# A change to a kernel

A Trainium2 kernel in raw Bass. Each change is traced through the code before it is run; then its result is given, and at the end why.

## The inputs

From the reference program:

~~~python
kernel_name = 'mk_adaln_d1_jaxref_r2_3463e7'
_drawn_inputs = setup_inputs
def setup_inputs(seed: int=0):
    np.random.seed(seed)
    _w = jnp.asarray
    def _L0_attn_setup():
        import jax, jax.numpy as jnp
        import numpy as np
        D_MODEL = 512
        N_HEAD = 16
        SEG = 128
        HEAD_DIM = D_MODEL // N_HEAD
        SCALE = 1.0 / HEAD_DIM ** 0.5
        key = jax.random.key(seed)
        ks = jax.random.split(key, 9)
        B, L, D = (4, 2048, D_MODEL)
        s = 1.0 / np.sqrt(D)
        x = jax.random.normal(ks[0], (B, L, D), dtype=jnp.float32)
        Wq = jax.random.uniform(ks[1], (D, D), jnp.float32, -s, s)
        bq = jax.random.uniform(ks[2], (D,), jnp.float32, -s, s)
        Wk = jax.random.uniform(ks[3], (D, D), jnp.float32, -s, s)
        bk = jax.random.uniform(ks[4], (D,), jnp.float32, -s, s)
        Wv = jax.random.uniform(ks[5], (D, D), jnp.float32, -s, s)
        bv = jax.random.uniform(ks[6], (D,), jnp.float32, -s, s)
        Wo = jax.random.uniform(ks[7], (D, D), jnp.float32, -s, s)
        bo = jax.random.uniform(ks[8], (D,), jnp.float32, -s, s)
        return {'x': x, 'Wq': Wq, 'bq': bq, 'Wk': Wk, 'bk': bk, 'Wv': Wv, 'bv': bv, 'Wo': Wo, 'bo': bo}
    _L0_attn_in = _L0_attn_setup()
    def _L0_ffn_setup():
        import jax, jax.numpy as jnp
        import numpy as np
        B, S, D, H, E = (8, 1024, 512, 2048, 16)
        key = jax.random.key(seed)
        ks = jax.random.split(key, 4)
        sd = 1.0 / np.sqrt(D).astype(np.float32)
        sh = 1.0 / np.sqrt(H).astype(np.float32)
        return {'x': jax.random.normal(ks[0], (B, S, D), jnp.float32), 'Wg': jax.random.normal(ks[1], (D, E), jnp.float32) * sd, 'bg': jnp.zeros((E,), jnp.float32), 'W1': jax.random.normal(ks[2], (E, D, H), jnp.float32) * sd, 'b1': jnp.zeros((E, H), jnp.float32), 'W2': jax.random.normal(ks[3], (E, H, D), jnp.float32) * sh, 'b2': jnp.zeros((E, D), jnp.float32)}
    _L0_ffn_in = _L0_ffn_setup()
    _L0_c = _w((lambda *s: np.random.randn(*s).astype(np.float32) * 0.05)(4, 512))
    _L0_wmod = _w((lambda *s: np.random.randn(*s).astype(np.float32) * 0.05)(512, 6 * 512) * 512 ** (-0.5))
    _d = {'L0_attn_x': _L0_attn_in['x'], 'L0_attn_Wq': _L0_attn_in['Wq'], 'L0_attn_bq': _L0_attn_in['bq'], 'L0_attn_Wk': _L0_attn_in['Wk'], 'L0_attn_bk': _L0_attn_in['bk'], 'L0_attn_Wv': _L0_attn_in['Wv'], 'L0_attn_bv': _L0_attn_in['bv'], 'L0_attn_Wo': _L0_attn_in['Wo'], 'L0_attn_bo': _L0_attn_in['bo'], 'L0_ffn_Wg': _L0_ffn_in['Wg'], 'L0_ffn_bg': _L0_ffn_in['bg'], 'L0_ffn_W1': _L0_ffn_in['W1'], 'L0_ffn_b1': _L0_ffn_in['b1'], 'L0_ffn_W2': _L0_ffn_in['W2'], 'L0_ffn_b2': _L0_ffn_in['b2'], 'L0_c': _L0_c, 'L0_wmod': _L0_wmod}
    _x0 = _d['L0_attn_x']
    _d['L0_attn_x'] = jax.random.normal(jax.random.fold_in(jax.random.key(seed), 1), (4, 2048, 512), dtype=_x0.dtype)
    del _x0
    return _d
def setup_inputs(seed=0):
    import zlib
    import numpy as np
    out = dict(_drawn_inputs(seed))
    spreads = {'L0_ffn_bg': (0.0, 0.466), 'L0_ffn_b1': (0.0, 0.8), 'L0_ffn_b2': (0.0, 0.8)}
    factors = {'L0_attn_bq': 25.503, 'L0_attn_bk': 64.0, 'L0_attn_bv': 6.748, 'L0_attn_bo': 7.74}
    for name, (base, spread) in spreads.items():
        noise = np.random.default_rng([zlib.crc32(name.encode()), seed]).standard_normal(out[name].shape)
        drawn = base * np.exp(spread * noise) if base else spread * noise
        out[name] = jnp.asarray(drawn.astype(out[name].dtype))
    for name, factor in factors.items():
        out[name] = (out[name] * factor).astype(out[name].dtype)
    return out
~~~

## The kernel

This version passes the check below. Parts that the changes do not touch are left out, as marked.

~~~python
from contextlib import ExitStack
import concourse.bass as bass
from concourse import mybir
F32 = mybir.dt.float32
F32R = mybir.dt.float32r
BF16 = mybir.dt.bfloat16
I32 = mybir.dt.int32
ACT = mybir.ActivationFunctionType
ALU = mybir.AluOpType
AX_X = mybir.AxisListType.X
P = 128
GS = 4
ROWS = GS * P
# ... lines 14 to 20 left out
SA, CA, GA, SB, CB, GB, VC = range(7)
class Group:
    def __init__(self, half, par):
        self.half, self.par, self.n = half, par, half * 2 + par
    def plus(self, k):
        q = self.par + k
        return Group(self.half + q // 2, q % 2)
def build_block(nc, x, wq, bq, wk, bk, wv, bv, wo, bo, wg, bg, w1, b1, w2, b2, cond, wmod, out):
    NBATCH, L, D = x.shape
    T = NBATCH * L
    KC = D // P
    NG = T // ROWS
# ... lines 33 to 35 left out
    H = w1.shape[2]
# ... lines 37 to 39 left out
    HC = HB // P
    assert D == 512 and ROWS == 512 and CAP == ROWS and KC == 4 and HC == 4 and NSEG == 64 and NB % 2 == 0
    x_rows = x.rearrange("b l d -> (b l) d")
    out_rows = out.rearrange("b l d -> (b l) d")
    mod_dram = nc.dram_tensor("mod_rows", (NBATCH, 7, D), F32, kind="Internal").ap()
    qc_dram = nc.dram_tensor("query_consts", (NBATCH, 1), F32, kind="Internal").ap()
# ... lines 46 to 74 left out
    ident = keep("ident", [P, P], F32)
# ... lines 76 to 105 left out
    sb_col, cb_col = sc_t, bk_cols
    q_const = keep("q_const", [P, 4], F32)
# ... lines 108 to 117 left out
    first_sel, first_pick, tile_no, slot_no, place, first_key, first_tab, first_f = over(
# ... lines 119 to 127 left out
    xr = over(r_xr, ("xr0", full, F32), ("xr1", full, F32))
    gt, = over(r_gt, ("gt", full, F32))
    u_hi, u_lo = over(r_u, ("u_hi", full, F32R), ("u_lo", full, F32R))
    h2 = over(r_h2, ("h2_0", full, F32), ("h2_1", full, F32))
    h2t, = over(r_h2t, ("h2t", full, F32))
# ... lines 133 to 136 left out
    ga_tab, cb_tab, sb_tab, vc_tab = over(r_tab, *((f"{k}_tab", batch_rows, F32) for k in ("ga", "cb", "sb", "vc")))
# ... lines 138 to 149 left out
    modr, sc_rows = over(r_h2, ("modr", [NBATCH, 7, D], F32), ("sc_rows", [NBATCH, D], F32))
# ... lines 151 to 162 left out
    raw = over(r_raw0, ("raw0", full, F32)) + over(r_xa, ("raw1", full, F32), ("raw2", full, F32)) \
        + over(r_ht, ("raw3", full, F32))
    w1_hi, w1_lo, w2_hi, w2_lo = [None] * 2, [None] * 2, [None] * 2, [None] * 2
    w1_hi[0], w1_lo[0] = over(r_m, ("w1_hi0", full, F32R), ("w1_lo0", full, F32R))
    w1_hi[1], w1_lo[1] = over(r_v, ("w1_hi1", full, F32R), ("w1_lo1", full, F32R))
# ... lines 168 to 170 left out
    xh, = over(r_gt, ("xh", full, F32))
# ... lines 172 to 182 left out
    banks = [stack.enter_context(nc.psum_tensor(f"bank{i}", [P, 512], F32)) for i in range(8)]
    big, (t1_last, pt_bank, lg_bank, pos_bank) = banks[:4], banks[4:]
    s_bank = big[3]
    y_bank, h_bank = banks[:4], banks[4:]
    def sem(name):
        return stack.enter_context(nc.semaphore(name))
# ... lines 189 to 192 left out
    cond_in, bias_in, wv_in, wo_in, summ_in = (sem(f"{k}_in") for k in ("cond", "bias", "wv", "wo", "summ"))
    wqk_in = [sem(f"wqk_in{k}") for k in range(KC)]
    wm_in = [sem(f"wm_in{i}") for i in range(6)]
    wg_in, bg_in, bo_in, bqk_in, b1_in = (sem(f"{k}_in") for k in ("wg", "bg", "bo", "bqk", "b1"))
    pro_full, pro_evac = sem("pro_full"), sem("pro_evac")
# ... lines 198 to 204 stand in the diff
    gsum_masked, gsum_negb, gsum_exp, gsum_prob = (sem(f"gsum_{k}") for k in ("masked", "negb", "exp", "prob"))
    g_gated, g_stored, table_cleared = (sem(k) for k in ("g_gated", "g_stored", "table_cleared"))
    x_in = [sem(f"x_in{i}") for i in range(2)]
    xr_in = [sem(f"xr_in{i}") for i in range(2)]
    xr_summed = [sem(f"xr_summed{i}") for i in range(2)]
    ln1_step, ln1_ready, ln1_rstd, xn_done = (sem(k) for k in ("ln1_step", "ln1_ready", "ln1_rstd", "xn_done"))
    t1_full, ht_full, ht_split, qc_raw, qc_ready = (sem(k) for k in (
        "t1_full", "ht_full", "ht_split", "qc_raw", "qc_ready"))
    gt_full, gt_done, u_full, u_hi_done, u_split = (sem(k) for k in (
        "gt_full", "gt_done", "u_full", "u_hi_done", "u_split"))
    s_full, mx_step, negb_ready, exp_done, prec_ready, prob_ready = (sem(k) for k in (
        "s_full", "mx_step", "negb_ready", "exp_done", "prec_ready", "prob_ready"))
    pt_full, pt_hi_done, pt_split, av_full, av_taken = (sem(k) for k in (
        "pt_full", "pt_hi_done", "pt_split", "av_full", "av_taken"))
    x2_ready, ln2_step, ln2_ready, ln2_rstd, xn2_done, h2_ready = (sem(k) for k in (
        "x2_ready", "ln2_step", "ln2_ready", "ln2_rstd", "xn2_done", "h2_ready"))
    x2_stored = [sem(f"x2_stored{i}") for i in range(2)]
    shift_stored = [sem(f"shift_stored{i}") for i in range(2)]
    h2_stored = [sem(f"h2_stored{i}") for i in range(2)]
    h2t_full, h2t_done, parts_full, parts_out, lg_full = (sem(k) for k in (
        "h2t_full", "h2t_done", "parts_full", "parts_out", "lg_full"))
# ... lines 226 to 231 left out
    w1_in = [sem(f"w1_in{i}") for i in range(2)]
    w2_in = [sem(f"w2_in{i}") for i in range(2)]
    w1_hi_done, w1_hi_half, w1_split, w2_hi_done, w2_split = (sem(k) for k in (
        "w1_hi_done", "w1_hi_half", "w1_split", "w2_hi_done", "w2_split"))
    first_in, xh_cleared = sem("first_in"), sem("xh_cleared")
    first_step, first_ready, first_full = (sem(k) for k in ("first_step", "first_ready", "first_full"))
    rows_cleared, xo_in, b2_in = sem("rows_cleared"), sem("xo_in"), sem("b2_in")
    xh_in = [sem(f"xh_in{j}") for j in range(GS)]
# ... lines 240 to 253 left out
    def batch_of(g):
        return g.n // GPB
    def group_rows(rows, g):
        return rows[bass.ds(g.n * ROWS, ROWS), :].rearrange("(s p) d -> p s d", p=P)
# ... lines 258 to 269 left out
    Z3, Z2, Z1, Z = (Group(NG // 2 - 2 + q // 2, q % 2) for q in range(4))
# ... lines 271 to 284 left out
    @block.sync
    def _(sp):
        def w_rows(w):
# ... lines 288 to 293 stand in the diff
        sp.dma_start(sc_rows[:], cond).then_inc(cond_in, 16)
        for i, b in enumerate((bq, bk, bv)):
            sp.dma_start(bias_rows[KC * i:KC * (i + 1), :], b.rearrange("(c p) -> c p", p=P)).then_inc(bias_in, 16)
# ... lines 297 to 303 left out
        load_x(Group(0, 0))
        for i, b in enumerate((bq, bk)):
            sp.dma_start(bqk[:, i, :], b.rearrange("(a d) -> a d", a=1).to_broadcast([NBATCH, D])).then_inc(bqk_in, 16)
        sp.dma_start(g_x[:], x_rows.rearrange("(n p) d -> n p d", p=P)[:, 0, :]).then_inc(summ_in, 16)
        sp.dma_start(bo_row[:], bo.rearrange("(a d) -> a d", a=1)).then_inc(bo_in, 16)
        sp.dma_start(bg_bc[:], bg.rearrange("(a d) -> a d", a=1).to_broadcast([P, E])).then_inc(bg_in, 16)
# ... lines 310 to 313 left out
        sp.wait_ge(init_made, 2)
        sp.dma_start(table_dram.rearrange("(p a) c -> p a c", p=P), table_init[:]).then_inc(table_cleared, 16)
        sp.wait_ge(pro_full, FIRST4 + 1)
# ... lines 317 to 325 stand in the diff
            seg = slice(b * (NSEG // NBATCH), (b + 1) * (NSEG // NBATCH))
            sp.dma_start(g_b[seg, :], mod_dram[b:b + 1, VC, :].to_broadcast([NSEG // NBATCH, D])).then_inc(vcg_in, 16)
            sp.dma_start(q_const_g[seg, :], qc_dram[b:b + 1, :].to_broadcast([NSEG // NBATCH, 1])).then_inc(vcg_in, 16)
        sp.dma_start(vc_tab[:], spread(VC, P)).then_inc(tab_in, 16)
# ... lines 330 to 340 stand in the diff
        sp.dma_start(cb_tab[:], spread(CB, P)).then_inc(late_tab_in, 16)
        sp.wait_ge(table_cleared, 16)
        sp.dma_start(sb_tab[:], spread(SB, P)).then_inc(late_tab_in, 16)
        def iteration(i, cur, prev, load2):
            if cur:
                if not isinstance(i.n, int) or i.n >= 2:
# ... lines 347 to 358 stand in the diff
            if prev:
                g = i.plus(-1)
                sp.wait_ge(x2_ready, 4 * g.n + 4)
                sp.dma_start(group_rows(out_rows, g), xr[g.par][:]).then_inc(x2_stored[g.par], 16)
        iteration(Group(0, 0), True, False, True)
        iteration(Group(0, 1), True, True, True)
        with sp.Fori(1, NG // 2 - 1) as half:
            for par in range(2):
                iteration(Group(half, par), True, True, True)
        def load_w1(n, par):
            sp.dma_start(raw[2 * par][:], w1_block(n)).then_inc(w1_in[par], 16)
        def load_w2(n, par):
            sp.dma_start(raw[2 * par + 1][:], w2_block(n)).then_inc(w2_in[par], 16)
# ... lines 372 to 380 left out
        for n in range(NG - 2, NG):
            iteration(Group(n // 2, n % 2), True, True, False)
        sp.wait_ge(s_full, NG)
        sp.wait_ge(qc_raw, 4 * NG)
# ... lines 385 to 388 left out
        for par in range(2):
            sp.wait_ge(scattered[par], 16 * GS * (NG // 2 - 1))
        sp.wait_ge(u_full, 4 * NG)
        slots = table_dram.rearrange("(e p j) c -> p e j c", p=P, j=GS)
        sp.dma_start(first_tab[:], slots[:, 0, :, :]).then_inc(first_in, 16)
        for par in range(2):
            sp.wait_ge(scattered[par], 16 * GS * (NG // 2))
        sp.dma_start(table[:], slots).then_inc(table_in, 16)
        sp.dma_start(b2_bc[:], b2[0:1, :].to_broadcast([P, D])).then_inc(b2_in, 16)
        def expert(e, first, last):
            for b in range(NB):
# ... lines 400 to 406 left out
                if b == 1 and not first:
                    sp.wait_ge(y_taken, 4 * e)
                    stand_alone(sp, sp_passed)
                    sp.dma_start(b2_bc[:], b2[bass.ds(e, 1), :].to_broadcast([P, D])).then_inc(b2_in, 16)
# ... lines 411 to 414 left out
        for par in range(2):
            sp.wait_ge(x2_stored[par], 16 * (NG // 2))
# ... lines 417 to 419 left out
    def _(pe):
# ... lines 421 to 500 left out
        def g_tile(g, j):
# ... lines 502 to 506 left out
            last.then_inc(gt_full, 1)
# ... lines 508 to 588 left out
        def attend(g, s):
            split3(pe, big[s][:, :], pt_hi[:, s, :], pt_lo[:, s, :], u_hi[:, s, :], u_lo[:, s, :], True, True) \
                .then_inc(av_full, 1)
        def values(s):
# ... lines 593 to 595 left out
            last.then_inc(u_full, 1)
        def router(g):
            pe.wait_ge(h2t_done, 4 * g.n + 4)
# ... lines 599 to 602 left out
        def scores(g, bank):
# ... lines 604 to 608 left out
            last.then_inc(s_full, 1)
        def keep_busy(times, bank):
            for _ in range(times):
                pe.matmul(bank[:, :], ident[:], ga_tab[:, 0, :], start=True, stop=True)
        def last_turns():
            scores(Z, t1_last)
            router(Z2)
            for s in range(GS):
                pe.wait_ge(av_taken, 4 * Z1.n + s + 1)
                values(s)
                if s == 0:
                    pe.wait_ge(parts_out, Z2.n + 1)
                    turn_parts()
                elif s == 1:
                    ranks(Z2)
                elif s == 2:
                    pe.wait_ge(lg_step, Z2.n + 1)
                    pe.wait_ge(prob_ready, Z.n + 1)
                    turn_probs()
            pe.wait_ge(pt_split, Z.n + 1)
            for s in range(GS):
                pe.wait_ge(u_split, 4 * Z.n + s + 1)
# ... lines 631 to 637 stand in the diff
            router(Z1)
            pe.wait_ge(parts_out, Z1.n + 1)
            turn_parts()
            def first_slots(which):
                pe.wait_ge(first_ready, which + 1)
                for s in range(GS):
                    last = pe.matmul(t1_last[:, 0:GS], first_sel[:, which, s, :], first_pick[:, which, s, :],
                                     start=(which == 0 and s == 0), stop=(which == 1 and s == GS - 1))
                if which == 1:
                    last.then_inc(first_full, 1)
            for s in range(GS):
                if s == GS - 1:
                    ranks(Z1)
                pe.wait_ge(xn2_done, 4 * Z.n + s + 1)
                for k in range(KC):
                    last = pe.transpose(big[k][:, chunk(s)], h2[Z.par][:, s, chunk(k)], ident[:])
                    if s == GS - 1:
                        last.then_inc(h2t_full, 1)
            keep_busy(3, lg_bank)
            router(Z)
            pe.wait_ge(parts_out, Z.n + 1)
            pe.wait_ge(lg_step, Z1.n + 1)
# ... lines 660 to 663 left out
        def iteration(i, cur, prev, prev2, nxt, prev3, last_turn=False):
# ... lines 665 to 678 left out
            if prev2:
                pe.wait_ge(h2_ready, 4 * p2.n + 4)
                for k in range(KC):
# ... lines 682 to 687 left out
                    last.then_inc(h2t_full, 1)
            if prev3:
                ranks(i.plus(-3))
            if g_tiles:
                if prev2:
                    pe.wait_ge(h2t_done, 4 * p2.n + 1)
# ... lines 694 to 697 left out
            if g_tiles:
                if prev2:
                    pe.wait_ge(h2t_done, 4 * p2.n + 2)
# ... lines 701 to 703 left out
            if prev:
                pe.wait_ge(u_split, 4 * p1.n + 4)
                pe.wait_ge(pt_split, p1.n + 1)
                if prev2:
                    pe.wait_ge(h2t_done, 4 * p2.n + 4)
# ... lines 709 to 713 left out
            if cur:
                for s in range(GS):
                    if prev:
                        pe.wait_ge(av_taken, 4 * p1.n + s + 1)
# ... lines 718 to 757 left out
        def gathered_transpose(e, rows):
            wait_past(pe, relu_done, 4 * NB * e)
            def tile(j):
                pe.wait_ge(xh_in[j], 16 * (e + 1))
# ... lines 762 to 819 left out
        def expert(e):
            rows = rows_of(e)
            rows_before = rows_of(e - 1)
            with pe.Fori(0, NB // 2) as half:
                n = NB * e + 2 * half
                hidden(n, half, 0, e, rows)
                with pe.If(half > 0):
# ... lines 827 to 829 left out
                hidden(n + 1, half, 1, e, rows)
                with pe.If(half > 0):
# ... lines 832 to 835 left out
            with pe.If(e < E - 1):
                gathered_transpose(e + 1, rows_of(e + 1))
        pe.wait_ge(pos_full, NG)
# ... lines 839 to 845 stand in the diff
            expert(e)
        results(E - 1, NB - 1, rows_of(E - 1))
    @block.scalar
    def _(act):
        def copy_out(q, dst, src, scale=1.0):
            act.wait_ge(pro_full, q + 1)
            act.activation(dst, src, ACT.Copy, scale=scale).then_inc(pro_evac, 1)
        act.wait_ge(cond_in, 16)
        act.activation(sc_tmp[:], sc_rows[:], ACT.Exp, scale=-1.0).then_inc(sc_step, 1)
        act.wait_ge(wv_in, 16)
        for k in range(KC):
            act.activation(wv_hi[:, k, :], wv_s[:, k, :], ACT.Copy).then_inc(wv_hi_done, 1)
# ... lines 858 to 861 left out
        act.activation(bias_col[:], pro_bank(BCOL)[:, 0:3 * KC], ACT.Copy)
        act.wait_ge(init_made, DVE_MADE)
        act.activation(bv_pad[:, :, 0], pro_bank(BCOL)[:, 2 * KC:3 * KC], ACT.Copy)
        act.activation(bk_cols[:], pro_bank(BCOL)[:, KC:2 * KC].unsqueeze(2).to_broadcast([P, KC, NBATCH]),
                       ACT.Copy).then_inc(pro_evac, 1)
# ... lines 867 to 869 left out
        act.activation(modr[:, VC, :], quadrant(FIRST4, 1, NBATCH), ACT.Copy)
        act.activation(modr[:, SA, :], quadrant(FIRST4, 2, NBATCH), ACT.Copy)
        act.activation(modr[:, CA, :], quadrant(FIRST4, 3, NBATCH), ACT.Copy)
# ... lines 873 to 878 left out
        act.activation(g_a[:], g_x[:], ACT.Identity, bias=NR2[0:NSEG, 0:1], scale=RS2[0:NSEG, 0:1]).then_inc(gsum_xn, 1)
        def modulate(g):
            for k in range(KC):
                act.wait_ge(t1_full, 4 * g.n + k + 1)
                act.wait_ge(pro_evac, MCOL + 1)
                for rows in (ht_hi, ht[g.par]):
                    ins = act.activation(rows[:, k, :], t1_bank(g, k)[:, :], ACT.Identity,
                                         bias=mod_col[:, 0, k, bass.ds(batch_of(g), 1)],
                                         scale=mod_col[:, 1, k, bass.ds(batch_of(g), 1)])
                ins.then_inc(ht_full, 1)
        def empty_u(g, s):
            act.wait_ge(u_full, 4 * g.n + s + 1)
            act.activation(u_hi[:, s, :], big[s][:, :], ACT.Copy).then_inc(u_hi_done, 1)
        def add_u(g, j):
            act.wait_ge(gt_full, 4 * g.n + j + 1)
            act.activation(gt[:, j, :], big[j][:, :], ACT.Identity, bias=u_col[:, j:j + 1]).then_inc(gt_done, 1)
# ... lines 895 to 908 left out
        for k in range(KC):
            ins = act.activation(gg_t[:, k, :], pro_bank(GGT)[:, k * NSEG:(k + 1) * NSEG], ACT.Identity,
                                 bias=u_col[:, k:k + 1])
# ... lines 912 to 915 left out
        act.activation(pg[:, 0:NSEG], sg[:], ACT.Exp, bias=NEGB[0:NSEG, 0:1], scale=SCALE,
# ... lines 917 to 919 left out
        act.activation(cb_col[:].rearrange("p k b -> p (k b)"), pro_bank(SCOL)[:, KC * NBATCH:2 * KC * NBATCH], ACT.Copy)
        copy_out(SCOL, sb_col[:].rearrange("p k b -> p (k b)"), pro_bank(SCOL)[:, 0:KC * NBATCH])
        copy_out(PGT, pg_t[:], pro_bank(PGT)[0:NSEG, 0:NSEG])
        empty_u(Group(0, 0), 0)
        empty_u(Group(0, 0), 1)
        copy_out(GAROW, g_b[:], pro_bank(GAROW)[0:NSEG, :])
        copy_out(TG, g_a[:], pro_bank(TG)[0:NSEG, :])
        def exps(g, bank):
            act.wait_ge(negb_ready, g.n + 1)
            for s in range(GS):
                act.activation(prob[:, s, :], bank[:, chunk(s)], ACT.Exp, bias=NEGB[:, s:s + 1], scale=SCALE,
# ... lines 931 to 934 left out
        def empty_parts(g):
            act.wait_ge(parts_full, g.n + 1)
            act.activation(logit_parts[:], lg_bank[:, :], ACT.Copy).then_inc(parts_out, 1)
        def probs_high(g):
            act.wait_ge(pt_full, g.n + 1)
            act.activation(pt_hi[:].rearrange("p s t -> p (s t)"), pt_bank[:, :], ACT.Copy).then_inc(pt_hi_done, 1)
# ... lines 941 to 976 stand in the diff
            normalise2(Z, 3)
            router_exp(Z1)
            for k in range(KC):
                act.wait_ge(h2t_full, 4 * Z.n + k + 1)
                act.activation(h2t[:, k, :], big[k][:, :], ACT.Identity,
                               bias=sb_col[:, k, batch_of(Z):batch_of(Z) + 1],
                               scale=cb_col[:, k, batch_of(Z):batch_of(Z) + 1]).then_inc(h2t_done, 1)
            empty_parts(Z)
            router_exp(Z)
        def iteration(i, cur, prev, prev2, nxt, prev3, last_turn=False):
            n = i.n
            p1, p2 = i.plus(-1), i.plus(-2)
            g_tiles = cur and not (isinstance(n, int) and n == 0)
# ... lines 990 to 996 left out
            if prev2:
                for k in range(KC):
                    act.wait_ge(h2t_full, 4 * p2.n + k + 1)
                    act.activation(h2t[:, k, :], big[(k + 2) % 4][:, :], ACT.Identity,
                                   bias=sb_col[:, k, bass.ds(batch_of(p2), 1)]).then_inc(h2t_done, 1)
# ... lines 1002 to 1035 left out
        def w2_high(n, e, b):
            act.wait_ge(w2_in[b % 2], 16 * (NB // 2 * e + b // 2 + 1))
            results_done(act, e, b)
            act.activation(w2_hi[b % 2][:], raw[2 * (b % 2) + 1][:], ACT.Copy).then_inc(w2_hi_done, 1)
        def w1_high(n, e, b):
            act.wait_ge(w1_in[b % 2], 16 * (NB // 2 * e + b // 2 + 1))
            wait_past(act, h1_full, 4 * n - 4)
            act.activation(w1_hi[b % 2][:, W1_ACT, :], raw[2 * (b % 2)][:, W1_ACT, :], ACT.Copy).then_inc(w1_hi_half, 1)
        def relu(e, b, j):
# ... lines 1045 to 1050 left out
            bias = b1_col[:, bass.ds(e * (H // P) + b * HC + j, 1)]
            act.activation(h1_hi[b % 2][:, j, :], h_bank[j][:, :], ACT.Relu, bias=bias)
            act.activation(h1_f[:, j, :], h_bank[j][:, :], ACT.Relu, bias=bias).then_inc(relu_done, 1)
# ... lines 1054 to 1059 left out
        def rows_high(e):
            for k in range(KC):
                act.wait_ge(bt_full, 4 * e + k + 1)
                act.activation(bt_hi[:, k, :], h_bank[k][:, :], ACT.Copy).then_inc(bt_hi_done, 1)
# ... lines 1064 to 1086 left out
    def _(dve):
# ... lines 1088 to 1099 left out
        dve.tensor_scalar(sc_tmp[:], sc_tmp[:], 1.0, None, ALU.add).then_inc(sc_step, 1)
# ... lines 1101 to 1115 left out
        def layer_stats(g, rows, step, ready, per_step, st, mvt, ve, mn, used, parts=P, segs=GS):
# ... lines 1117 to 1124 left out
            dve.tensor_scalar(ve[0:parts, 0:segs], mvt[0:parts, 0:segs, 1], EPS, None, ALU.add).then_inc(ready, 1)
            dve.tensor_scalar(mn[0:parts, 0:segs], mvt[0:parts, 0:segs, 0], -1.0, None, ALU.mult).then_inc(ready, 1)
        def stats1(g):
            dve.wait_ge(x_in[g.par], 16 * (g.half + 1))
# ... lines 1129 to 1156 left out
        dve.tensor_tensor(modr[:, VC, :], modr[:, VC, :], modr[:, CA, :], ALU.mult).then_inc(mod_fixed, 1)
# ... lines 1158 to 1166 left out
        def query_row(g, s):
            wait_past(dve, qc_raw, 4 * g.n + s)
            dve.scalar_tensor_tensor(out=qc_junk[:], in0=xa[g.par][:, s, :], scalar=1.0,
                                     in1=vc_tab[:, bass.ds(batch_of(g), 1), :].rearrange("p b d -> p (b d)"),
                                     op0=ALU.mult, op1=ALU.mult, accum_out=QRAW[:, s:s + 1]).then_inc(qc_raw, 1)
        def query_const(g):
            dve.wait_ge(qc_raw, 4 * g.n + 4)
# ... lines 1174 to 1190 left out
        dve.tensor_tensor(hg, hg, each_summary(0), ALU.add).then_inc(hg_step, 1)
        dve.wait_ge(gsum_xn, 1)
        dve.wait_ge(vcg_in, 32 * NBATCH)
        dve.scalar_tensor_tensor(out=g_c[:], in0=g_a[:], scalar=1.0, in1=g_b[:], op0=ALU.mult, op1=ALU.mult,
                                 accum_out=q_const[0:NSEG, 3:4]).then_inc(gsum_step, 1)
# ... lines 1196 to 1212 left out
        dve.scalar_tensor_tensor(out=MXC[0:NSEG, 0:1], in0=MX[0:NSEG, 0:1], scalar=SCALE, in1=q_const[0:NSEG, 3:4],
                                 op0=ALU.mult, op1=ALU.add).then_inc(gsum_step, 1)
        dve.wait_ge(gsum_step, 6)
        dve.tensor_tensor(NEGB[0:NSEG, 0:1], q_const[0:NSEG, 3:4], MXC[0:NSEG, 0:1], ALU.subtract).then_inc(gsum_negb, 1)
# ... lines 1217 to 1222 left out
        dve.tensor_tensor(brow[0:1, :], brow[0:1, :], bo_row[:], ALU.add).then_inc(brow_ready, 1)
# ... lines 1224 to 1229 left out
        def route_logits(g):
# ... lines 1231 to 1233 left out
            dve.tensor_reduce(lg[:], parts[:, :, 0:E, :], AX_X, ALU.add).then_inc(lg_step, 1)
            dve.wait_ge(lg_step, g.n + 1)
            dve.tensor_tensor(lg[:], lg[:], bg_bc[:].unsqueeze(1).to_broadcast(tok4), ALU.add).then_inc(route, 1)
# ... lines 1237 to 1239 left out
            dve.tensor_tensor(lg_d[:], lg[:], LG_MX.unsqueeze(2).to_broadcast(tok4), ALU.subtract).then_inc(route, 1)
            dve.wait_ge(route, r + 3)
            dve.scalar_tensor_tensor(out=lg_v[:], in0=lg_d[:], scalar=0.0, in1=eidx[:], op0=ALU.is_ge,
                                     op1=ALU.mult).then_inc(route, 1)
            dve.wait_ge(route, r + 4)
            dve.tensor_reduce(V_MIN, lg_v[:], AX_X, ALU.min).then_inc(route, 1)
            dve.wait_ge(route, r + 5)
            dve.tensor_tensor(onehot[:], lg_v[:], V_MIN.unsqueeze(2).to_broadcast(tok4), ALU.is_equal) \
                .then_inc(route, 1)
        def first_rows(g, which):
            f = 5 * which
            key, part = first_key[:, 2 * which, :], first_key[:, 2 * which + 1, :]
            pick = first_pick[:, which, :, :]
            dve.wait_ge(made, POOL_MADE + 3)
            dve.wait_ge(route, RT * g.n + 12)
            dve.scalar_tensor_tensor(out=part, in0=TILE, scalar=-float(P), in1=RANK, op0=ALU.mult, op1=ALU.add) \
                .then_inc(first_step, 1)
            dve.tensor_tensor(pick, TILE.unsqueeze(2).to_broadcast([P, GS, GS]), tile_no[:], ALU.is_equal) \
                .then_inc(first_step, 1)
            dve.wait_ge(first_step, f + 1)
            dve.scalar_tensor_tensor(out=key, in0=V_MIN, scalar=float(KEY_STEP), in1=part, op0=ALU.mult, op1=ALU.add) \
                .then_inc(first_step, 1)
            dve.wait_ge(first_step, f + 2)
            dve.tensor_tensor(pick, pick, place[:, GS * which:GS * which + GS].unsqueeze(2).to_broadcast([P, GS, GS]),
                              ALU.mult).then_inc(first_step, 1)
            dve.wait_ge(first_step, f + 4)
# ... lines 1266 to 1271 stand in the diff
            dve.tensor_scalar(shift, found, 0.0, float(Z1.n * ROWS - 1 - NO_TOKEN), ALU.is_gt, ALU.mult) \
                .then_inc(first_step, 1)
            dve.wait_ge(first_step, FIRST_TAB)
            dve.tensor_tensor(total, found, first_f[:, 0, :], ALU.add).then_inc(first_step, 1)
            dve.wait_ge(first_step, FIRST_TAB + 2)
            dve.tensor_tensor(tok_h[:], shift, total, ALU.add).then_inc(tok_h_ready, 1)
        def route_slots(g, which=None):
            r = RT * g.n
            dve.wait_ge(pos_full, g.n + 1)
            dve.wait_ge(route, r + 6)
            dve.tensor_tensor(lg_r[:], pos_bank[:, 0:GS * E].rearrange("p (s e) -> p s e", e=E), onehot[:], ALU.mult) \
                .then_inc(route, 1)
            dve.wait_ge(route, r + 7)
            dve.reduce_sum(RANK, lg_r[:], AX_X).then_inc(route, 1)
            dve.wait_ge(route, r + 8)
            dve.tensor_scalar(OVER, RANK, float(CAP), float(NO_TOKEN), ALU.is_ge, ALU.mult).then_inc(route, 1)
            dve.tensor_tensor(over_tile[:], RANK.unsqueeze(2).to_broadcast([P, GS, GS - 1]), tile_ends[:], ALU.is_ge) \
                .then_inc(route, 1)
            dve.wait_ge(route, r + 9)
            dve.scalar_tensor_tensor(out=SLOT_A, in0=RANK, scalar=float(GS), in1=OVER, op0=ALU.mult, op1=ALU.add) \
                .then_inc(route, 1)
            dve.wait_ge(route, r + 10)
            dve.reduce_sum(TILE, over_tile[:], AX_X).then_inc(route, 1)
            if which is not None:
                first_rows(g, which)
            dve.wait_ge(route, r + 11)
            dve.scalar_tensor_tensor(out=SLOT_B, in0=V_MIN, scalar=float(CAP), in1=SLOT_A, op0=ALU.mult, op1=ALU.add) \
                .then_inc(route, 1)
            dve.wait_ge(route, r + 13)
            dve.scalar_tensor_tensor(out=SLOT_A, in0=TILE, scalar=1.0 - GS * P, in1=SLOT_B, op0=ALU.mult, op1=ALU.add) \
                .then_inc(route, 1)
            dve.wait_ge(route, r + 14)
            wait_past(dve, scattered[g.par], 16 * GS * g.half)
            dve.tensor_scalar(slot_i[g.par][:], SLOT_A, float(E * CAP), None, ALU.add).then_inc(route, 1)
            dve.tensor_reduce(osum[:], onehot[:].rearrange("p s e -> p e s"), AX_X, ALU.add).then_inc(route, 1)
            dve.wait_ge(route, r + 16)
            dve.tensor_tensor(count[:], count[:], osum[:], ALU.add).then_inc(route, 1)
            if which == 1:
                first_index()
            dve.wait_ge(route_exp, g.n + 1)
            dve.reduce_sum(LG_SUM, lg_e[:], AX_X).then_inc(route, 1)
            dve.wait_ge(route, r + 18)
            dve.reciprocal(pay[g.par][:, :, 1].bitcast(F32), LG_SUM).then_inc(route, 1)
            dve.tensor_copy(pay[g.par][:, :, 0], tokids[:, bass.ds(g.n * GS, GS)]).then_inc(route, 1)
        def largest(g, bank):
            dve.wait_ge(s_full, g.n + 1)
# ... lines 1318 to 1320 left out
            dve.scalar_tensor_tensor(out=MXC, in0=MX, scalar=SCALE, in1=QCS2[g.par], op0=ALU.mult, op1=ALU.add) \
# ... lines 1322 to 1324 left out
        def probabilities(g):
# ... lines 1326 to 1328 left out
            dve.tensor_tensor(prob[:], prob[:], PREC.unsqueeze(2).to_broadcast([P, GS, P]), ALU.mult) \
                .then_inc(prob_ready, 1)
        def probs_low(g):
            dve.wait_ge(pt_hi_done, g.n + 1)
            dve.tensor_tensor(pt_lo[:].rearrange("p s t -> p (s t)"), pt_bank[:, :],
                              pt_hi[:].rearrange("p s t -> p (s t)").bitcast(F32), ALU.subtract).then_inc(pt_split, 1)
        def residual(g, s):
            dve.wait_ge(av_full, 4 * g.n + s + 1)
            dve.tensor_tensor(h2[g.par][:, s, :], big[s][:, :],
                              ga_tab[:, bass.ds(batch_of(g), 1), :].rearrange("p b d -> p (b d)"), ALU.mult) \
                .then_inc(av_taken, 1)
            dve.wait_ge(av_taken, 4 * g.n + s + 1)
            dve.tensor_tensor(xr[g.par][:, s, :], xr[g.par][:, s, :], h2[g.par][:, s, :], ALU.add) \
                .then_inc(x2_ready, 1)
        def values_low(g, s):
# ... lines 1344 to 1349 stand in the diff
                .then_inc(h2_ready, 1)
        def last_turns():
# ... lines 1352 to 1372 stand in the diff
            route_logits(Z1)
# ... lines 1374 to 1381 stand in the diff
            n = i.n
            p1, p2, p3 = i.plus(-1), i.plus(-2), i.plus(-3)
            if prev:
# ... lines 1385 to 1391 left out
            if prev3:
                route_slots(p3)
            if prev:
                probs_low(p1)
# ... lines 1396 to 1400 left out
            if prev:
                if isinstance(n, int) and n == 1:
                    dve.wait_ge(late_tab_in, 48)
                if not isinstance(n, int) or n >= 3:
                    dve.wait_ge(h2_stored[p1.par], 16 * p1.half)
                dve.wait_ge(xr_summed[p1.par], 16 * (p1.half + 1))
                for s in range(GS):
                    residual(p1, s)
                dve.wait_ge(x2_ready, 4 * p1.n + 4)
# ... lines 1410 to 1422 left out
        def split_w1(n, e, b):
            dve.wait_ge(w1_in[b % 2], 16 * (NB // 2 * e + b // 2 + 1))
            wait_past(dve, h1_full, 4 * n - 4)
            dve.tensor_copy(w1_hi[b % 2][:, W1_DVE, :], raw[2 * (b % 2)][:, W1_DVE, :]).then_inc(w1_hi_done, 1)
            dve.wait_ge(w1_hi_done, n + 1)
# ... lines 1428 to 1458 left out
        def result_rows(e):
            for i in range(GS):
# ... lines 1461 to 1465 left out
                dve.tensor_tensor(yo[:, j, :], y_bank[j][:, :], b2_bc[:], ALU.add).then_inc(y_taken, 1)
        def last_rows(e):
# ... lines 1468 to 1473 left out
            for j in range(GS):
                dve.wait_ge(bias_step, j + 1)
                dve.tensor_tensor(xo[:, j, :], xo[:, j, :], yo[:, j, :], ALU.add).then_inc(bias_step, 1)
            for i in range(GS):
                q, j = 4 * e + i, GS - 1 - i
                dve.wait_ge(bias_step, 2 * GS)
                dve.wait_ge(y_full, q + 1)
                dve.tensor_tensor(yo[:, j, :], y_bank[j][:, :], gb_rows[:, j, :], ALU.mult).then_inc(y_scaled, 1)
                dve.wait_ge(y_scaled, q + 1)
# ... lines 1483 to 1489 stand in the diff
        tok = table[:].rearrange("p e j c -> p (e j) c")
        def expert_tables():
            dve.wait_ge(table_in, 16)
# ... lines 1493 to 1495 left out
            for b in range(2, NBATCH + 1):
                dve.wait_ge(index_step, b)
                dve.scalar_tensor_tensor(out=batch_f[:, b - 1, :], in0=tok_f[:], scalar=float(L * b),
                                         in1=batch_f[:, b - 2, :], op0=ALU.is_ge, op1=ALU.add).then_inc(index_step, 1)
            dve.wait_ge(index_step, NBATCH + 1)
            dve.tensor_scalar(gb_index[:], batch_f[:, NBATCH - 1, :], 7.0, float(GB), ALU.mult, ALU.add) \
# ... lines 1502 to 1505 left out
        def next_index(e):
            for j in range(GS):
                dve.wait_ge(xh_in[j], 16 * (e + 1))
# ... lines 1509 to 1546 left out
    def _(pool):
        pool.memset(ident[:], 0.0).then_inc(ident_made, 1)
# ... lines 1549 to 1576 left out
        def normalise1(g):
# ... lines 1578 to 1580 left out
            for s in range(GS):
                pool.tensor_scalar(xa[g.par][:, s, :], xa[g.par][:, s, :], RS1[:, s:s + 1], NR1[:, s:s + 1], ALU.mult,
                                   ALU.add).then_inc(xn_done, 1)
# ... lines 1584 to 1595 left out
        def scatter(g):
            pool.wait_ge(route, RT * g.n + RT)
            stand_alone(pool, pool_passed)
            for s in range(GS):
                pool.indirect_dma_start(out=table_dram, out_offset=bass.IndirectOffsetOnAxis(slot_i[g.par][:, s:s + 1], 0),
                                        in_=pay[g.par][:, s, :], in_offset=None, bounds_check=E * CAP - 1,
                                        oob_is_err=False).then_inc(scattered[g.par], 16)
        def gather(rows, source, tokens, done, n=T):
            for j in range(GS - 1, -1, -1):
                pool.indirect_dma_start(out=rows[:, j, :], out_offset=None, in_=source,
                                        in_offset=bass.IndirectOffsetOnAxis(tokens[:, j:j + 1], 0), bounds_check=n - 1,
                                        oob_is_err=False).then_inc(done[j] if isinstance(done, list) else done, 16)
        def gather_h(e):
# ... lines 1609 to 1611 left out
            gather(xh, h2_dram, tok_h, xh_in)
        def store_h2(g, rows=None):
            pool.wait_ge(h2_ready, 4 * g.n + 4)
            pool.wait_ge(shift_stored[g.par], 16 * (g.half + 1))
            stand_alone(pool, pool_passed)
# ... lines 1617 to 1623 stand in the diff
            pool.iota(tile_no[:], pattern=[[0, GS], [1, GS]], base=0, channel_multiplier=0,
                      allow_small_or_imprecise_dtypes=True).then_inc(made, 1)
            pool.iota(place[:], pattern=[[P, 2 * GS]], base=1, channel_multiplier=1,
                      allow_small_or_imprecise_dtypes=True).then_inc(made, 1)
            for lo in (0, 2):
                both = slice(lo, lo + 2)
                pool.wait_ge(ln2_ready, 2 * Z.n + lo + 2)
# ... lines 1631 to 1636 stand in the diff
            pool.wait_ge(xh_cleared, GS)
            gather_h(0)
            scatter(Z1)
            scatter(Z)
        def add_global(g):
            pool.wait_ge(xr_in[g.par], 16 * (g.half + 1))
            stand_alone(pool, pool_passed)
            part = global_dram[bass.ds(g.n * GS, GS), :].unsqueeze(0).to_broadcast([P, GS, D])
            pool.dma_start(xr[g.par][:], part, accum_op=ALU.add).then_inc(xr_summed[g.par], 16)
        def iteration(i, prev, nxt, prev3):
            p1 = i.plus(-1)
            b = batch_of(p1)
            if nxt:
                normalise1(i.plus(1))
            if prev3:
                scatter(i.plus(-3))
            if isinstance(i.n, int) and i.n == 0:
                pool.wait_ge(g_stored, 16)
            add_global(i)
            if prev:
                inverse_root(p1.n, ln2_ready, ln2_rstd, VE2, MN2, RS2, NR2)
                if isinstance(i.n, int) and i.n == 1:
# ... lines 1659 to 1682 left out
        def finish_rows(e):
            pool.wait_ge(xo_in, 16 * GS * (e + 1))
            for i in range(GS):
                q, j = 4 * e + i, GS - 1 - i
                if not (isinstance(e, int) and e == E - 1):
# ... lines 1688 to 1691 left out
                    pool.tensor_tensor(yo[:, j, :], yo[:, j, :], xo[:, j, :], ALU.add).then_inc(y_ready, 1)
# ... lines 1693 to 1697 left out
        for par in range(2):
            pool.wait_ge(x2_stored[par], 16 * (NG // 2))
# ... lines 1700 to 1729 left out
~~~

## The check

Each version is built for the chip and then run in the instruction-level simulator with its race detector on. The run must end, and the outputs must be finite and agree with the reference within bounds. A version can fail by a data race, a semaphore race, a deadlock, NaN or inf, wrong values, a read of memory that it has not written, or a refusal by the build. The simulator fills memory that was never written with NaN and refuses most reads of bytes that still belong to an earlier tile. The race detector takes semaphore waits and drains, with what follows from them, as order. Queue order serves between TensorE's matmuls and transposes, except in the row-tile case below; on another engine it does not order a compute instruction's write after an earlier compute instruction's read, whatever the distance. It also counts as data races, when nothing orders them, two engines on one PSUM bank and 32-partition quadrant, reads included; two matmuls from different row tiles of one tiling mode into one bank and quadrant; and two Pool instructions in which different Q7 cores both read or both write the same 16 partitions, the cores being counted from each operand's start partition. A wait on an engine's compute instruction covers its earlier compute instructions. Most reads of SBUF or PSUM bytes last written under another tensor's name are refused, padding included.

## Change 1, to the kernel above

~~~diff
--- before.py
+++ after.py
@@ -198,7 +198,8 @@
     sc_step = sem("sc_step")
     cast_made, split_made, wv_hi_done, hg_step = (sem(k) for k in ("cast_made", "split_made", "wv_hi_done", "hg_step"))
     fix_step, mod_fixed = sem("fix_step"), sem("mod_fixed")
-    vc_stored, mod_stored = sem("vc_stored"), sem("mod_stored")
+    mod_stored = sem("mod_stored")
+    u_scaled = sem("u_scaled")
     brow_ready = sem("brow_ready")
     vcg_in, tab_in, late_tab_in = sem("vcg_in"), sem("tab_in"), sem("late_tab_in")
     gsum_stats, gsum_rstd, gsum_xn, gsum_step = (sem(f"gsum_{k}") for k in ("stats", "rstd", "xn", "step"))
@@ -288,6 +289,8 @@
             return w.rearrange("(c p) n -> p c n", p=P)
         def load_x(g):
             sp.dma_start(xa[g.par][:], group_rows(x_rows, g)).then_inc(x_in[g.par], 16)
+        def load_xr(g):
+            sp.dma_start(xr[g.par][:], group_rows(x_rows, g)).then_inc(xr_in[g.par], 16)
         for k in range(KC):
             sp.dma_start(wk_s[:, k, :], wk[chunk(k), :]).then_inc(wqk_in[k], 16)
             sp.dma_start(wq_s[:, k, :], wq[chunk(k), :]).then_inc(wqk_in[k], 16)
@@ -317,9 +320,9 @@
         for m in (GA, SB, CB, GB):
             load_wmod(m)
         sp.wait_ge(mod_fixed, 1)
-        sp.dma_start(mod_dram[:, VC, :], modr[:, VC, :]).then_inc(vc_stored, 16)
-        sp.dma_start(qc_dram, q_const[0:NBATCH, 0:1]).then_inc(vc_stored, 16)
-        sp.wait_ge(vc_stored, 32)
+        sp.dma_start(mod_dram[:, VC, :], modr[:, VC, :]).then_inc(mod_stored, 16)
+        sp.dma_start(qc_dram, q_const[0:NBATCH, 0:1]).then_inc(mod_stored, 16)
+        sp.wait_ge(mod_stored, 32)
         def spread(row, n):
             return mod_dram[:, row, :].unsqueeze(0).to_broadcast([n, NBATCH, D])
         for b in range(NBATCH):
@@ -330,11 +333,15 @@
         sp.dma_start(qc_bc[:], qc_dram.rearrange("b a -> a b").to_broadcast([P, NBATCH])).then_inc(tab_in, 16)
         sp.wait_ge(pro_full, LATE4 + 1)
         load_x(Group(0, 1))
+        load_xr(Group(0, 0))
         sp.wait_ge(mod_fixed, 2)
         sp.dma_start(mod_dram[:, 0:VC, :], modr[:, 0:VC, :]).then_inc(mod_stored, 16)
+        sp.wait_ge(t1_full, 4)
+        sp.wait_ge(qc_raw, 4)
+        load_x(Group(1, 0))
         sp.wait_ge(g_gated, 1)
         sp.dma_start(global_dram, g_ga[:]).then_inc(g_stored, 16)
-        sp.wait_ge(mod_stored, 16)
+        sp.wait_ge(mod_stored, 48)
         sp.wait_ge(pro_evac, PRO_END)
         sp.dma_start(ga_tab[:], spread(GA, P)).then_inc(late_tab_in, 16)
         sp.wait_ge(g_stored, 16)
@@ -347,12 +354,13 @@
                     sp.wait_ge(xn2_done, 4 * i.n - 4)
                     stand_alone(sp, sp_passed)
                     sp.wait_ge(x2_stored[i.par], 16 * i.half)
-                sp.dma_start(xr[i.par][:], group_rows(x_rows, i)).then_inc(xr_in[i.par], 16)
+                if not isinstance(i.n, int) or i.n >= 1:
+                    load_xr(i)
                 if isinstance(i.n, int) and i.n == 0:
                     sp.wait_ge(late_tab_in, 48)
                 shift = sb_tab[:, bass.ds(batch_of(i), 1), :].to_broadcast([P, GS, D])
                 sp.dma_start(group_rows(h2_dram, i), shift).then_inc(shift_stored[i.par], 16)
-            if load2:
+            if load2 and (not isinstance(i.n, int) or i.n >= 1):
                 sp.wait_ge(t1_full, 4 * i.n + 4)
                 sp.wait_ge(qc_raw, 4 * i.n + 4)
                 load_x(i.plus(2))
@@ -631,7 +639,7 @@
                 attend(Z, s)
             pe.wait_ge(h2_ready, 4 * Z1.n + 4)
             for k in range(KC):
-                pe.wait_ge(av_taken, 4 * Z.n + k + 1)
+                pe.wait_ge(x2_ready, 4 * Z.n + k + 1)
                 for s in range(GS):
                     last = pe.transpose(big[k][:, chunk(s)], h2[Z1.par][:, s, chunk(k)], ident[:])
                 last.then_inc(h2t_full, 1)
@@ -839,7 +847,7 @@
         pe.wait_ge(route, RT * NG)
         pe.matmul(pos_bank[0:1, 0:E], ones[:, 0:1], count[:], start=True, stop=True).then_inc(count_full, 1)
         pe.wait_ge(rows_counted, 1)
-        keep_busy(14, y_bank[0])
+        keep_busy(4, y_bank[0])
         gathered_transpose(0, None)
         first_expert()
         with pe.Fori(1, E) as e:
@@ -941,36 +949,42 @@
         def normalise2(g, s):
             act.activation(h2[g.par][:, s, :], xr[g.par][:, s, :], ACT.Identity, bias=NR2[:, s:s + 1],
                            scale=RS2[:, s:s + 1]).then_inc(xn2_done, 1)
+        def empty_scaled(s):
+            act.wait_ge(u_scaled, s + 1)
+            act.activation(u_hi[:, s, :], big[s][:, :], ACT.Copy).then_inc(u_hi_done, 1)
+        def columns1(k):
+            act.wait_ge(h2t_full, 4 * Z1.n + k + 1)
+            act.activation(h2t[:, k, :], big[k][:, :], ACT.Identity,
+                           bias=sb_col[:, k, batch_of(Z1):batch_of(Z1) + 1]).then_inc(h2t_done, 1)
         def last_turns():
+            act.wait_ge(w1_in[0], 16)
+            act.wait_ge(gt_full, 4 * NG)
+            act.activation(w1_hi[0][:], raw[0][:], ACT.Copy).then_inc(w1_hi_done, 1)
             empty_parts(Z2)
+            act.wait_ge(s_full, NG)
+            for j in range(GS):
+                act.activation(xh[:, j, :].rearrange("p (a b) -> p a b", b=P),
+                               ident[:].unsqueeze(1).to_broadcast([P, KC, P]), ACT.Copy, scale=0.0) \
+                    .then_inc(xh_cleared, 1)
             exps(Z, t1_last)
             router_exp(Z2)
-            empty_u(Z, 0)
             act.wait_ge(ln2_rstd, 2 * Z1.n + 2)
             normalise2(Z1, 0)
             normalise2(Z1, 1)
-            empty_u(Z, 1)
+            empty_scaled(0)
+            empty_scaled(1)
             normalise2(Z1, 2)
+            probs_high(Z)
+            empty_scaled(2)
             normalise2(Z1, 3)
-            empty_u(Z, 2)
-            probs_high(Z)
-            empty_u(Z, 3)
-            act.wait_ge(w1_in[0], 16)
-            act.wait_ge(gt_full, 4 * NG)
-            act.activation(w1_hi[0][:], raw[0][:], ACT.Copy).then_inc(w1_hi_done, 1)
-            for k in range(KC):
-                act.wait_ge(h2t_full, 4 * Z1.n + k + 1)
-                act.activation(h2t[:, k, :], big[k][:, :], ACT.Identity,
-                               bias=sb_col[:, k, batch_of(Z1):batch_of(Z1) + 1]).then_inc(h2t_done, 1)
-                if k == 1:
-                    act.wait_ge(s_full, NG)
-                    for j in range(GS):
-                        act.activation(xh[:, j, :].rearrange("p (a b) -> p a b", b=P),
-                                       ident[:].unsqueeze(1).to_broadcast([P, KC, P]), ACT.Copy, scale=0.0) \
-                            .then_inc(xh_cleared, 1)
+            empty_scaled(3)
+            columns1(0)
+            columns1(1)
+            columns1(2)
             act.wait_ge(ln2_rstd, 2 * Z.n + 2)
             normalise2(Z, 0)
             normalise2(Z, 1)
+            columns1(3)
             empty_parts(Z1)
             act.wait_ge(ln2_rstd, 2 * Z.n + 4)
             normalise2(Z, 2)
@@ -1266,6 +1280,8 @@
             dve.tensor_tensor(first_sel[:, which, :, :], slot_no[:].unsqueeze(1).to_broadcast([P, GS, P]),
                               key.unsqueeze(2).to_broadcast([P, GS, P]), ALU.is_equal).then_inc(first_ready, 1)
         def first_index():
+            dve.wait_ge(first_in, 16)
+            dve.tensor_copy(first_f[:, 0, :], first_tab[:, :, 0]).then_inc(first_step, 1)
             found = t1_last[:, 0:GS]
             shift, total = first_f[:, 1, :], first_f[:, 2, :]
             dve.wait_ge(first_full, 1)
@@ -1344,6 +1360,12 @@
             dve.wait_ge(u_hi_done, 4 * g.n + s + 1)
             dve.tensor_tensor(u_lo[:, s, :], big[s][:, :], u_hi[:, s, :].bitcast(F32), ALU.subtract) \
                 .then_inc(u_split, 1)
+        def scale_values(s):
+            dve.wait_ge(u_full, 4 * Z.n + s + 1)
+            dve.tensor_tensor(big[s][:, :], big[s][:, :], ga_tab[:, batch_of(Z), :], ALU.mult).then_inc(u_scaled, 1)
+        def last_residual(s):
+            dve.wait_ge(av_full, 4 * Z.n + s + 1)
+            dve.tensor_tensor(xr[Z.par][:, s, :], xr[Z.par][:, s, :], big[s][:, :], ALU.add).then_inc(x2_ready, 1)
         def scale_rows(s):
             dve.wait_ge(xn2_done, 4 * Z.n + s + 1)
             dve.tensor_tensor(xr[Z1.par][:, s, :], h2[Z.par][:, s, :], cb_tab[:, batch_of(Z), :], ALU.mult) \
@@ -1352,21 +1374,24 @@
             largest(Z, t1_last)
             route_logits(Z2)
             probabilities(Z)
+            scale_values(0)
+            scale_values(1)
             values_low(Z, 0)
             values_low(Z, 1)
+            scale_values(2)
+            probs_low(Z)
             values_low(Z, 2)
-            probs_low(Z)
-            route_slots(Z2)
+            scale_values(3)
+            dve.wait_ge(xr_summed[Z.par], 16 * (Z.half + 1))
+            last_residual(0)
             values_low(Z, 3)
-            dve.wait_ge(h2_stored[Z.par], 16 * Z.half)
-            dve.wait_ge(xr_summed[Z.par], 16 * (Z.half + 1))
-            residual(Z, 0)
-            residual(Z, 1)
+            last_residual(1)
             dve.wait_ge(xn2_done, 4 * Z.n)
             half_stats(Z, 0)
-            residual(Z, 2)
-            residual(Z, 3)
+            last_residual(2)
+            last_residual(3)
             half_stats(Z, 2)
+            route_slots(Z2)
             dve.wait_ge(x2_stored[Z1.par], 16 * (Z1.half + 1))
             scale_rows(0)
             scale_rows(1)
@@ -1374,8 +1399,6 @@
             scale_rows(2)
             scale_rows(3)
             route_slots(Z1, 0)
-            dve.wait_ge(first_in, 16)
-            dve.tensor_copy(first_f[:, 0, :], first_tab[:, :, 0]).then_inc(first_step, 1)
             route_logits(Z)
             route_slots(Z, 1)
         def iteration(i, cur, prev, prev2, nxt, prev3, last_turn=False):
@@ -1483,7 +1506,7 @@
                 dve.tensor_tensor(yo[:, j, :], yo[:, j, :], xo[:, j, :], ALU.add).then_inc(y_ready, 1)
         dve.wait_ge(count_full, 1)
         dve.tensor_copy(expert_rows[:, 0:E], pos_bank[0:1, 0:E]).then_inc(rows_counted, 1)
-        dve.wait_ge(xh_in[GS - 1], 16)
+        dve.wait_ge(xh_in[GS - 2], 16)
         dve.wait_ge(w1_hi_done, 1)
         dve.tensor_tensor(w1_lo[0][:], raw[0][:], w1_hi[0][:].bitcast(F32), ALU.subtract).then_inc(w1_split, 1)
         rows_low(0)
@@ -1617,7 +1640,6 @@
             rows = h2[g.par] if rows is None else rows
             pool.dma_start(group_rows(h2_dram, g), rows[:], accum_op=ALU.add).then_inc(h2_stored[g.par], 16)
         def last_turns():
-            scatter(Z2)
             pool.wait_ge(u_full, 4 * NG)
             pool.iota(slot_no[:], pattern=[[1, P]], base=-E * KEY_STEP, channel_multiplier=0,
                       allow_small_or_imprecise_dtypes=True).then_inc(made, 1)
@@ -1631,6 +1653,7 @@
                 pool.tensor_tensor(RS2[:, both], VE2[:, both], half_neg[:, both], ALU.pow).then_inc(ln2_rstd, 1)
                 pool.wait_ge(ln2_rstd, 2 * Z.n + lo + 1)
                 pool.tensor_tensor(NR2[:, both], MN2[:, both], RS2[:, both], ALU.mult).then_inc(ln2_rstd, 1)
+            scatter(Z2)
             store_h2(Z, xr[Z1.par])
             for par in range(2):
                 pool.wait_ge(h2_stored[par], 16 * (NG // 2))
~~~

### Trace

1. The diff, hunk by hunk.
   - `vc_stored` is dropped: its two DMAs and the 32 wait go to `mod_stored`, whose later wait becomes 48. `u_scaled` is new.
   - `load_xr` is factored out. `xr[0]` for group 0 and `xa[0]` for group 2 are loaded in the SP prologue, and iteration 0 skips both.
   - PE: the transposes of Z1 into `big[k]` wait on `x2_ready` instead of `av_taken`. `keep_busy` goes from 14 to 4.
   - ACT: `last_turns` is reordered. `w1_hi[0]` and the `xh` clears come first, and `empty_scaled` replaces `empty_u(Z, s)`.
   - DVE: `scale_values` multiplies `big[s]` by `ga_tab` in place, and `last_residual` replaces `residual(Z, s)`. `route_slots(Z2)` moves after `half_stats(Z, 2)`. The `first_tab` copy (semaphore `first_step`) moves into `first_index`. A wait on `xh_in` takes index GS-2.
   - Pool: `scatter(Z2)` moves behind the `ln2_rstd` loop.

2. `mod_stored`: the first two DMAs give 32, SP waits for 32, and only then is the third issued, giving 48. The waits at 32 and 48 are each the full sum of what has been issued, so no partial increments can satisfy them. The Trainium skill's DMA page says only the full count means landed, and both waits are full counts.

3. Prologue loads. `load_x(Group(1, 0))` waits `t1_full >= 4` and `qc_raw >= 4`, the same values that iteration 0 used. Could SP block before something those waits need? `qc_raw` needs `vc_tab`, whose DMA is issued earlier. `g_stored` gates Pool's `add_global(0)`, which comes after `normalise1`. The DVE lines that place `query_row` for group 0 are left out, so this stays open. `load_xr(Group(0, 0))` waits only for `pro_full` at LATE4+1. The other tenants of `r_xr` are in left-out lines, so this is open too. Iteration 1 loads `xr[1]`, and loop trips call `load_xr` with a symbolic n; each group is loaded once.

4. `scale_values(s)`: one input is PSUM `big[s]`, the other SBUF `ga_tab`, and the output is 4-byte PSUM. The skill allows VectorE one PSUM input, so it is legal. It waits `u_full` at 4·Z.n+s+1. ACT reads `big[s]` after `u_scaled >= s+1`, and `values_low(Z, s)` reads after `u_hi_done`. PE rewrites `big[s]` in `attend` after `u_split`. Each bank has one engine at a time. Arithmetically, `ga` is per output column, so P·(u·ga) equals (P·u)·ga.

5. `last_residual(s)` reads `big[s]` after `av_full` and increments `x2_ready`. PE's Z1 transposes wait `x2_ready` at 4·Z.n+k+1, so bank k is read before it is overwritten. Does an unprinted line still wait for `av_taken` past 4·Z.n? None printed does.

6. Cycle check across PE, ACT and DVE in the last turns. PE runs values(0), `turn_parts`, values(1), ranks(Z2), values(2), `turn_probs`, values(3), then the attends. DVE runs `route_logits(Z2)`, `probabilities`, scales 0 and 1, lows 0 and 1, scale 2, `probs_low`, low 2, scale 3, residual 0, low 3. ACT runs `empty_scaled` 0 and 1, `probs_high`, `empty_scaled` 2, then `normalise2(Z1, 3)` and `empty_scaled(3)`.
   - `probs_high` needs `pt_full`, after values(2), whose inputs `prob_ready` and `lg_step` are already past on DVE.
   - `attend(Z, 0)` needs `pt_split` and `u_split` at 4·Z.n+1, both before residual 0 on DVE. No cycle here.
   - ACT's early `gt_full >= 4 * NG` and `s_full >= NG` come from PE's last iteration and its `scores(Z, t1_last)`. The left-out `scores` body decides the rest.

7. Pool: `scatter(Z2)` waits `route` at RT·Z2.n+RT. DVE reaches `route_slots(Z2)` only after `half_stats(Z, 2)`, and by then Pool's `ln2_ready` waits are met. The order is consistent, and `route` still counts Z2's logits, Z2's slots, then Z1's logits.

8. The `first_step` count. The increments in `first_rows` are `part`, the first `pick`, `key` and the second `pick`, with no line left out between them, so a call adds 4. Its `first_sel` write increments `first_ready` instead. The base is `f = 5 * which`, and the waits are f+1, f+2 and f+4.
   - Before the change: `route_slots(Z1, 0)` brings it to 4. The copy `dve.tensor_copy(first_f[:, 0, :], first_tab[:, :, 0]).then_inc(first_step, 1)` makes 5. `route_slots(Z, 1)` then starts with f = 5 and reaches 9, which equals f+4. The stride of 5 is these 4 plus the copy.
   - After the change: `route_slots(Z1, 0)` leaves 4, and nothing is added before `route_slots(Z, 1)`.

9. Does the second call get through with the missing count? Start at 4, f = 5.
   - `part` makes 5, the first `pick` makes 6, and `wait_ge(first_step, 6)` passes.
   - `key` makes 7, and `wait_ge(first_step, 7)` passes.
   - The second `pick` makes 8. Next is `dve.wait_ge(first_step, f + 4)`, which asks for 9.
   The ninth increment is the copy, now inside `first_index()`. `route_slots` calls `first_rows(g, which)` first and `first_index()` only after `count` is updated. That copy stands behind the blocked wait on the same DVE stream.

10. Could another engine supply the ninth increment? Every printed increment of `first_step` is a DVE one in `first_rows`, `first_index` or the moved copy. The Pool iotas increment `made`. In `first_index`, `shift` and `total` also come later. `f = 5 * which` is not in the diff. FIRST_TAB is not printed, but its waits lie after the stall, so its value cannot help. DVE therefore stops at 8.

11. Downstream, `first_ready` never reaches 2, so PE's `first_slots(1)` cannot finish. `tok_h_ready` never comes, and Z's `route` steps never reach the count that `scatter(Z)` needs. SP's final `scattered` waits hang as well.

12. Remaining places: `xh_in[GS - 2]` is incremented by the second gather, since `gather` walks j downward from GS-1, so that wait asks for slightly more. The shorter `keep_busy` removes only dummy products.

13. Ranking: the prologue reuse of `r_xr` and the position of `query_row` are open only because their lines are left out. The short `first_step` count holds on every schedule. The forecast is a hang with DVE waiting for `first_step` 9 at a value of 8.

Verdict before the run: it deadlocks (chance of passing: 3 in 100).

### Result

The version deadlocked.

~~~text
DeadlockException: Deadlock detected!
simulate(): machine quiescent with 28 timeline(s) still parked — deadlock:
  core 0 I-2501: parked on SemWait { wait: SyncWait { sync_type: semaphore, id: 225, ant_name: Some("first_ready"), wait_mode: sem_ge_imm, wait_value: Some(2), wait_reg: None }, receive_overhead_ns: 29 }
  core 0 I-404: parked on SemWait { wait: SyncWait { sync_type: semaphore, id: 202, ant_name: Some("scattered0"), wait_mode: sem_ge_imm, wait_value: Some(512), wait_reg: None }, receive_overhead_ns: 0 }
  core 0 I-5863: parked on SemWait { wait: SyncWait { sync_type: semaphore, id: 234, ant_name: Some("bt_full"), wait_mode: sem_ge_imm, wait_value: Some(1), wait_reg: None }, receive_overhead_ns: 8 }
[cut]
~~~

## Trying a fix

Steps 8 to 11 found it: PE's parked `first_ready` 2 needs the second `first_rows`, which wants 9 of 8. `f` must advance by 4. Besides, `normalise2(Z, s)` might overwrite `h2[Z.par]` under Z2's store if nothing else stands in for the dropped `h2_stored` wait; it returns before `half_stats(Z, 0)`.

~~~diff
--- before.py
+++ after.py
@@ -1262,5 +1262,5 @@
                 .then_inc(route, 1)
         def first_rows(g, which):
-            f = 5 * which
+            f = 4 * which
             key, part = first_key[:, 2 * which, :], first_key[:, 2 * which + 1, :]
             pick = first_pick[:, which, :, :]
@@ -1388,4 +1388,5 @@
             last_residual(1)
             dve.wait_ge(xn2_done, 4 * Z.n)
+            dve.wait_ge(h2_stored[Z.par], 16 * Z.half)
             half_stats(Z, 0)
             last_residual(2)
~~~

The second call now starts at 4 and waits for 5, 6 and 8. The moved copy makes 9, `shift` 10 and `total` 11, which fits FIRST_TAB if it is 9, as the old final wait implies. The `h2_stored` wait counts Z2's store, which needs nothing later from DVE. Open risks are a race on `r_xr` in the prologue and orders that the old `residual` gave in left-out lines. Chance of passing: 77 in 100.

The patched version passed the check.

The run confirms the count repair `f = 4 * which`, which cures the hang; the patched version was not run on a chip. The added `h2_stored` wait was a guess at left-out lines: the message shows no such race. It takes back a wait that the change dropped, and whether it is needed rests on left-out lines. It holds `half_stats(Z, 0)` until Z2's store has landed.

## Why change 1 failed

The rule comes from the code: a wait for an absolute semaphore count needs that many increments that do not depend on the wait. Before the change, the `first_tab` copy stood between the two calls of `route_slots` that run `first_rows`, and so supplied the count that the base assumes.

A chip would be harmed too: the wait cannot be met in any timing, and the Trainium skill's page on debugging hangs lists unsatisfiable semaphore waits as a cause.

The trace in hindsight. The decision fell in steps 8 and 9, and step 11 predicted the parked waits on `first_ready` and `scattered`.

Doubts that rested on left-out lines were step 3 (the tenants of `r_xr`, the place of `query_row`), step 5 (an unprinted wait for `av_taken` past 4·Z.n) and step 6 (the body of `scores`). The patched version keeps those edits and passes, so in the check they neither race nor hang. FIRST_TAB, unprinted, also fits: the repaired count is again 9 before `shift`. The try named a second fault, on `h2[Z.par]`, but no run showed one.

To carry over. When an instruction that increments a counted semaphore is moved past a later call that waits on it, recount every absolute base, such as `f = 5 * which`, from the new order. An increment placed behind the wait on the same engine can never meet it.
